# A change to a kernel

A Trainium2 kernel in raw Bass. Each change is traced through the code before it is run; then its result is given, and at the end why.

## The inputs

From the reference program:

~~~python
kernel_name = 'mk_dlrm_tower_d1_rec_r8_d43d44'
~~~

The reference program's inputs, by name, type and shape:

~~~text
r_bottom_output: float32 [512, 128]
ids: int32 [512, 26]
tbl_0: float32 [12500, 128]
tbl_1: float32 [125000, 128]
tbl_2: float32 [1000, 128]
tbl_3: float32 [1250, 128]
tbl_4: float32 [12500, 128]
tbl_5: float32 [12500, 128]
tbl_6: float32 [1000, 128]
tbl_7: float32 [1000, 128]
tbl_8: float32 [1000, 128]
tbl_9: float32 [1250, 128]
tbl_10: float32 [1250, 128]
tbl_11: float32 [12500, 128]
tbl_12: float32 [12500, 128]
tbl_13: float32 [1000, 128]
tbl_14: float32 [12500, 128]
tbl_15: float32 [1250, 128]
tbl_16: float32 [12500, 128]
tbl_17: float32 [12500, 128]
tbl_18: float32 [12500, 128]
tbl_19: float32 [1000, 128]
tbl_20: float32 [1000, 128]
tbl_21: float32 [1000, 128]
tbl_22: float32 [1000, 128]
tbl_23: float32 [1000, 128]
tbl_24: float32 [1000, 128]
tbl_25: float32 [1000, 128]
W_top1: float32 [479, 512]
b_top1: float32 [512]
W_top2: float32 [512, 256]
b_top2: float32 [256]
W_top3: float32 [256, 1]
~~~

## The kernel

This version passes the check below. Lines that stand in the diff are not repeated here, as marked.

~~~python
from contextlib import ExitStack
import concourse.bass as bass
from concourse import mybir
F32 = mybir.dt.float32
F32R = mybir.dt.float32r
BF16 = mybir.dt.bfloat16
I32 = mybir.dt.int32
ALU = mybir.AluOpType
ACT = mybir.ActivationFunctionType
P = 128
B = 512
D = 128
TILES = B // P
LAST = TILES - 1
VOCAB = [12500, 125000, 1000, 1250, 12500, 12500, 1000, 1000, 1000, 1250, 1250, 12500, 12500, 1000, 12500, 1250, 12500,
         12500, 12500, 1000, 1000, 1000, 1000, 1000, 1000, 1000]
NTAB = len(VOCAB)
NF = NTAB + 1
PAIRS = NF * (NF - 1) // 2
# ... lines 20 to 37 stand in the diff
PRODUCTS = P // PACK
PAIR = 2
PAIR_ROWS = (PAIR - 1) * SLOT + NF
IN_BANK = 8
BANKS = PRODUCTS // IN_BANK
PAIR_CHUNKS = 4
COLS = PAIR_CHUNKS
BLOCKS = -(-NF // COLS)
# ... lines 46 to 54 stand in the diff
        columns, end = (at + REACH - 1) % BLOCKS, at + REACH
        while at < end:
            quadrant, first = divmod(at, BLOCKS)
            stop = min(BLOCKS, first + end - at)
            pieces.append((quadrant, first, stop, columns))
            at += stop - first
    return pieces
PIECES = plan_pieces()
PLACED = []
for depth in range(max(sum(p[0] == q for p in PIECES) for q in range(PACK))):
    for quadrant in range(PACK):
        here = [p for p in PIECES if p[0] == quadrant][::-1]
        if depth < len(here):
            under = max((n for n, p in enumerate(PLACED) if p[0] == quadrant), default=None)
            PLACED.append((quadrant, min(here[depth][2] * COLS, NF), here[depth][3], under))
def pair_place(a, b):
    for row, col in ((a, b), (b, a)):
        for quadrant, first, stop, columns in PIECES:
            if columns == col // COLS and first <= row // COLS < stop:
# ... lines 74 to 85 stand in the diff
            steps.append((ends[word], LAST, 0))
            continue
        step = names[word[0]]
        steps.append((step, 0, int(word[1:])) if step == "onehot" else (step, int(word[1]), int(word[2:] or 0)))
# ... lines 90 to 117 stand in the diff
    return max(n for n, (step, u, q) in enumerate(TURNS) if u == t)
def build(nc, bottom, ids, ids_onehot, tables, w1_pairs, w1_bottom, b1, w2, b2, w3, out):
    ctx = ExitStack()
    with ctx:
        def sb(name, shape, dt=F32):
            return ctx.enter_context(nc.sbuf_tensor(name, shape, dt))
        def ps(name, shape, dt=F32):
            return ctx.enter_context(nc.psum_tensor(name, shape, dt))
        def sem(name):
# ... lines 127 to 134 stand in the diff
        hi = sb("hi", [TP, SPLITS, CHUNKS, D], F32R)
        lo = sb("lo", [TP, SPLITS, CHUNKS, D], F32R)
        pick = sb("pick", [TP, CHUNKS // 2, 2, B], F32R)
        bot = sb("bot", [P, TILES, D])
        emb = sb("emb", [P, 2, GATHERED, D])
        embT = sb("embT", [P, B, SLOT])
        botT = sb("botT", [P, B])
        pairs = sb("pairs", [P, PAIR_CHUNKS, B])
        w1p = sb("w1p", [P, PAIR_CHUNKS, H1])
        w1b = sb("w1b", [P, H1])
        w2s = sb("w2s", [P, N1, H2])
        w3s = sb("w3s", [P, N2])
        b1s = sb("b1s", [P, N1])
        b2s = sb("b2s", [P, N2])
        h1 = sb("h1", [P, 2, N1, P])
        h2 = sb("h2", [P, 2, N2, P])
        y = sb("y", [1, B])
# ... lines 152 to 166 stand in the diff
        s_sel = sem("s_sel")
        s_idmm = sem("s_idmm")
        s_first = [sem(f"s_first_{h}") for h in range(2)]
        s_bottom = sem("s_bottom")
        s_raw = [sem(f"s_raw_{b}") for b in range(RAWS)]
        s_w1 = sem("s_w1")
        s_w2 = sem("s_w2")
        s_gather = [[sem(f"s_gather_{t}_{q}") for q in range(QUADS)] for t in range(TILES)]
# ... lines 175 to 180 stand in the diff
        s_less = sem("s_less")
        s_hi = sem("s_hi")
        s_lo = sem("s_lo")
        s_pick = sem("s_pick")
        s_picked = sem("s_picked")
        s_turn = sem("s_turn")
        s_turnD = sem("s_turnD")
        s_turnA = sem("s_turnA")
        s_gram = sem("s_gram")
        s_pairD = sem("s_pairD")
        s_pairA = sem("s_pairA")
        s_h1mm = sem("s_h1mm")
        s_h1 = sem("s_h1")
        s_h2mm = sem("s_h2mm")
        s_h2 = sem("s_h2")
        s_ymm = sem("s_ymm")
        s_y = sem("s_y")
        s_last1mm = sem("s_last1mm")
        s_last1D = sem("s_last1D")
        s_last1A = sem("s_last1A")
        s_last2mm = sem("s_last2mm")
        s_last2D = sem("s_last2D")
        s_last2A = sem("s_last2A")
        s_out = sem("s_out")
        block = ctx.enter_context(nc.Block())
        def load_table(eng, k):
            f = ONEHOT_TABLES[k]
            src = tables[f].rearrange("(p c) d -> p c d", c=CHUNKS)
            whole = TP // 16 * 16
            eng.dma_start(raw[0:whole, k % RAWS], src[0:whole]).then_inc(s_raw[k % RAWS], 16)
            eng.dma_start(raw[whole:TP, k % RAWS], src[whole:TP]).then_inc(s_raw[k % RAWS], 16)
        def load_first_table(eng, step):
            src = split_chunks(tables[ONEHOT_TABLES[0]].rearrange("(p c) d -> p c d", c=CHUNKS), 0, step)
            dst = split_chunks(raw[:, 0], 0, step)
            whole = TP // 16 * 16
            eng.dma_start(dst[0:whole], src[0:whole]).then_inc(s_first[step], 16)
# ... lines 217 to 225 stand in the diff
            load_first_table(sp, 0)
            load_first_table(sp, 1)
            for k in range(1, ONEHOT):
                if k >= RAWS:
                    sp.wait_ge(s_lo, split_steps(k - RAWS, CHUNKS // 2 - 1))
                load_table(sp, k)
# ... lines 232 to 242 stand in the diff
            sp.wait_ge(s_y, TILES)
            sp.dma_start(out.rearrange("b o -> o b"), y[:]).then_inc(s_out, 16)
            sp.wait_ge(s_out, 16)
        @block.gpsimd
        def _(pool):
            nc.gpsimd.memset(ident[:], 0.0).then_inc(s_ident0, 1)
            nc.gpsimd.iota(rowid[:], [[1, CHUNKS // 2]], base=0, channel_multiplier=CHUNKS,
                           allow_small_or_imprecise_dtypes=True).then_inc(s_rowid, 1)
            pool.wait_ge(s_ident0, 1)
            nc.gpsimd.affine_select(out=ident[:], in_=ident[:], compare_op=ALU.not_equal, fill=1.0, base=0,
                                    pattern=[[-1, P]], channel_multiplier=1).then_inc(s_ident, 1)
            pool.wait_ge(s_idx, 16)
            for t in range(TILES):
# ... lines 256 to 262 stand in the diff
                            bass.IndirectOffsetOnAxis(ap=idx[:, t, f:f + 1], axis=0),
                        ).then_inc(s_gather[t][q], 16)
        def wait_emptied(eng, n):
            eng.wait_ge(s_turnD if BY_DVE[n] else s_turnA, BY_DVE[:n + 1].count(BY_DVE[n]))
        def wait_turns(eng, n):
            if True in BY_DVE[:n + 1]:
                eng.wait_ge(s_turnD, BY_DVE[:n + 1].count(True))
            eng.wait_ge(s_turnA, BY_DVE[:n + 1].count(False))
        @block.tensor
        def _(pe):
            def bank_free(n):
                if BEFORE[n] is not None:
                    wait_emptied(pe, BEFORE[n])
            def turn_bottom(n):
# ... lines 277 to 320 stand in the diff
                nc.tensor.matmul(acc, w1b[:, n * P:(n + 1) * P], botT[:, t * P:(t + 1) * P], start=True, stop=False)
            def layer1_pairs(acc, t, n):
                for c in range(PAIR_CHUNKS):
                    last = nc.tensor.matmul(acc, w1p[:, c, n * P:(n + 1) * P], pairs[:, c, t * P:(t + 1) * P],
                                            start=False, stop=(c == PAIR_CHUNKS - 1))
                return last
            def layer1(t, n):
                if n == 0:
                    if t == 0:
                        pe.wait_ge(s_w1, 16 * (PAIR_CHUNKS + 2))
                    pe.wait_ge(s_pairD, moved(DVE, t + 1))
# ... lines 332 to 339 stand in the diff
                if t == 0:
                    pe.wait_ge(s_w2, 48)
                pe.wait_ge(s_h1, N1 * (t + 1))
                if t:
                    pe.wait_ge(s_h2, N2 * t)
                    pe.wait_ge(s_y, t)
                for n in range(N2):
                    for k in range(N1):
                        last = nc.tensor.matmul(h2_ps[:, n, :], w2s[:, k, n * P:(n + 1) * P], h1[:, t % 2, k, :],
                                                start=(k == 0), stop=(k == N1 - 1))
                last.then_inc(s_h2mm, 1)
            def layer3(t):
                pe.wait_ge(s_h2, N2 * (t + 1))
                for k in range(N2):
                    last = nc.tensor.matmul(h2_ps[0:1, N2, :], w3s[:, k:k + 1], h2[:, t % 2, k, :],
                                            start=(k == 0), stop=(k == N2 - 1))
                last.then_inc(s_ymm, 1)
            def fill(bank, times):
# ... lines 358 to 364 stand in the diff
                nc.tensor.matmul(idb_ps[k % 2], sel[:, k, :], idval[:], start=True, stop=True).then_inc(s_idmm, 1)
            pe.wait_ge(s_sel, 1)
# ... lines 367 to 390 stand in the diff
                    layer2(t)
                if step == "layer3":
# ... lines 393 to 399 stand in the diff
                    layer1_bottom(last1[2], t, 2)
                if step == "last_layer1":
                    pe.wait_ge(s_pairD, moved(DVE, TILES))
                    pe.wait_ge(s_pairA, moved(SCALAR, TILES))
                    layer1_bottom(last1[3], t, 3)
                    for n in range(N1):
                        layer1_pairs(last1[n], t, n).then_inc(s_last1mm, 1)
                if step == "last_layer2":
                    for k in range(N1):
                        pe.wait_ge(s_last1A if k % 2 else s_last1D, k // 2 + 1)
                        for n in range(N2):
                            last = nc.tensor.matmul(last2[n], w2s[:, k, n * P:(n + 1) * P], h1[:, t % 2, k, :],
                                                    start=(k == 0), stop=(k == N1 - 1))
                            if k == N1 - 1:
                                last.then_inc(s_last2mm, 1)
                if step == "last_layer3":
                    for k in range(N2):
                        pe.wait_ge(s_last2A if k % 2 else s_last2D, 1)
                        last = nc.tensor.matmul(last3, w3s[:, k:k + 1], h2[:, t % 2, k, :],
# ... lines 419 to 443 stand in the diff
            return y[:].rearrange("o (m s t) -> o t s m", s=PACK, t=TILES)[:, t]
        @block.vector
        def _(dve):
            def one_hot(k, first, end):
                dve.wait_ge(s_less, k + 1)
                for c in range(first, end):
                    if k:
                        if c < CHUNKS // 2 - 1:
                            dve.wait_ge(s_picked, (k - 1) * (CHUNKS // 2 - 1) + c + 1)
                        else:
                            dve.wait_ge(s_turn, turn("onehot", 0, k - 1) + 1)
                    nc.vector.tensor_scalar(pick[:, c], idb[:, k % IDBS], rowid[:, c:c + 1], None,
                                            ALU.is_equal).then_inc(s_pick, 1)
            def low_parts(k, step=0):
# ... lines 458 to 470 stand in the diff
            one_hot(0, 0, 2)
            low_parts(0)
            one_hot(0, 2, 3)
# ... lines 474 to 483 stand in the diff
                    n = turn(step, t, i)
# ... lines 485 to 497 stand in the diff
                            dve.wait_ge(s_pairD, moved(DVE, t) + BY_ENGINE[t][DVE].index((s, PLACED[n][3])) + 1)
                        move_pair(nc.vector.tensor_copy, t, n, s, s_pairD)
                if step == "layer3" and t < LAST - 1:
                    dve.wait_ge(s_ymm, t + 1)
                    nc.vector.tensor_copy(y_place(t), h2_ps[0:1, N2, :].rearrange("o (s m) -> o s m", s=PACK)).then_inc(s_y, 1)
                if step == "last_layer1":
                    for n in range(0, N1, 2):
                        dve.wait_ge(s_last1mm, n + 1)
                        nc.vector.tensor_scalar(h1[:, t % 2, n, :], last1[n], b1s[:, n:n + 1], 0.0,
                                                ALU.add, ALU.max).then_inc(s_last1D, 1)
                if step == "last_layer2":
                    dve.wait_ge(s_last2mm, 1)
                    nc.vector.tensor_scalar(h2[:, t % 2, 0, :], last2[0], b2s[:, 0:1], 0.0,
                                            ALU.add, ALU.max).then_inc(s_last2D, 1)
                if step == "last_layer3":
                    dve.wait_ge(s_ymm, TILES)
                    nc.vector.tensor_copy(y_place(t), last3.rearrange("o (s m) -> o s m", s=PACK)).then_inc(s_y, 1)
        @block.scalar
        def _(act):
            act.dma_start(idrow[:], ids_onehot).then_inc(s_idrow, 16)
            act.wait_ge(s_zeros, 1)
            nc.scalar.copy(scratch[:], zeros[:, 0:1])
            def less(k):
                act.wait_ge(s_idmm, k + 1)
                if k >= IDBS:
                    act.wait_ge(s_pick, (k - IDBS + 1) * CHUNKS // 2)
                nc.scalar.copy(idb[:, k % IDBS, 0, :], idb_ps[k % 2])
                nc.scalar.activation(idb[:, k % IDBS, 1, :], idb_ps[k % 2], ACT.Copy,
                                     bias=-float(CHUNKS // 2)).then_inc(s_less, 1)
            def high_parts(k, step=0):
                if k >= SPLITS:
                    act.wait_ge(s_turn, turn("onehot", 0, k - SPLITS) + 1)
                if k == 0:
                    act.wait_ge(s_first[step], 32)
                else:
# ... lines 533 to 564 stand in the diff
                            act.wait_ge(s_pairA, moved(SCALAR, t) + BY_ENGINE[t][SCALAR].index((s, PLACED[n][3])) + 1)
# ... lines 566 to 571 stand in the diff
                        nc.scalar.activation(h2[:, t % 2, n, :], h2_ps[:, n, :], ACT.Relu,
                                             bias=b2s[:, n:n + 1]).then_inc(s_h2, 1)
                if step == "layer3" and t == LAST - 1:
                    act.wait_ge(s_ymm, t + 1)
                    nc.scalar.copy(y_place(t), h2_ps[0:1, N2, :].rearrange("o (s m) -> o s m", s=PACK)).then_inc(s_y, 1)
                if step == "last_layer1":
                    for n in range(1, N1, 2):
                        act.wait_ge(s_last1mm, n + 1)
                        nc.scalar.activation(h1[:, t % 2, n, :], last1[n], ACT.Relu,
                                             bias=b1s[:, n:n + 1]).then_inc(s_last1A, 1)
                if step == "last_layer2":
                    act.wait_ge(s_last2mm, 2)
                    nc.scalar.activation(h2[:, t % 2, 1, :], last2[1], ACT.Relu,
                                         bias=b2s[:, 1:2]).then_inc(s_last2A, 1)
def kernel(**inputs):
    import numpy as np
    import concourse.bacc as bacc
    from concourse.bass_utils import run_bass_kernel_spmd
    feature = [0] + [f + 1 for f in SLOT_TABLE[1:]]
    w1 = np.asarray(inputs["W_top1"])
    w1_pairs = np.zeros((P, PAIR_CHUNKS, H1), w1.dtype)
    for b in range(NF):
        for a in range(b):
            low, high = sorted((feature[a], feature[b]))
            quadrant, chunk, row = pair_place(a, b)
            w1_pairs[SLOT * quadrant + row, chunk] = w1[low * NF - low * (low + 1) // 2 + high - low - 1]
    laid = {
        "bottom": inputs["r_bottom_output"],
        "ids": inputs["ids"],
        "ids_onehot": np.asarray(inputs["ids"])[:, ONEHOT_TABLES].T,
        "w1_pairs": w1_pairs,
        "w1_bottom": w1[PAIRS:],
        "b1": np.asarray(inputs["b_top1"]).reshape(N1, P).T,
        "w2": inputs["W_top2"],
        "b2": np.asarray(inputs["b_top2"]).reshape(N2, P).T,
        "w3": np.asarray(inputs["W_top3"]).reshape(N2, P).T,
    }
    for f in range(NTAB):
        laid[f"tbl_{f}"] = inputs[f"tbl_{f}"]
    nc = bacc.Bacc("TRN2", target_bir_lowering=False, num_devices=1)
    arrays, aps = {}, {}
    for name, a in laid.items():
        a = np.ascontiguousarray(a)
        arrays[f"in_{name}"] = a
        aps[name] = nc.dram_tensor(f"in_{name}", a.shape, mybir.dt.from_np(a.dtype), kind="ExternalInput").ap()
    out = nc.dram_tensor("out_y", (B, 1), F32, kind="ExternalOutput").ap()
    build(nc, aps["bottom"], aps["ids"], aps["ids_onehot"], [aps[f"tbl_{f}"] for f in range(NTAB)], aps["w1_pairs"],
          aps["w1_bottom"], aps["b1"], aps["w2"], aps["b2"], aps["w3"], out)
    r = run_bass_kernel_spmd(nc, [arrays], core_ids=[0])
    return r.results[0]["out_y"]
~~~

## The check

Each version is built for the chip and then run in the instruction-level simulator with its race detector on. The run must end, and the outputs must be finite and agree with the reference within bounds. A version can fail by a data race, a semaphore race, a deadlock, NaN or inf, wrong values, a read of memory that it has not written, or a refusal by the build. The simulator fills memory that was never written with NaN and refuses most reads of bytes that still belong to an earlier tile. The race detector takes semaphore waits and drains, with what follows from them, as order. Queue order serves between TensorE's matmuls and transposes, except in the row-tile case below; on another engine it does not order a compute instruction's write after an earlier compute instruction's read, whatever the distance. It also counts as data races, when nothing orders them, two engines on one PSUM bank and 32-partition quadrant, reads included; two matmuls from different row tiles of one tiling mode into one bank and quadrant; and two Pool instructions in which different Q7 cores both read or both write the same 16 partitions, the cores being counted from each operand's start partition. A wait on an engine's compute instruction covers its earlier compute instructions. Most reads of SBUF or PSUM bytes last written under another tensor's name are refused, padding included.

## Change 1, to the kernel above

~~~diff
--- before.py
+++ after.py
@@ -20,18 +20,21 @@
 CHUNKS = 8
 TROWS = 1000
 TP = TROWS // CHUNKS
-ONEHOT = 10
+FULL = 10
+ONEHOT = 11
+LATE_TILES = 2
+HALVED = (0, 1)
 RAWS = 4
 IDBS = 3
 SPLITS = 3
 AHEAD = 2
-WARM = (4, 8)
-FILLS = ()
+WARM = (4, 3, 3)
+EARLY = 3
 ONEHOT_TABLES = [f for f in range(NTAB) if VOCAB[f] == TROWS][:ONEHOT]
 GATHER_TABLES = [f for f in range(NTAB) if f not in ONEHOT_TABLES]
 SLOT_TABLE = [None] + ONEHOT_TABLES + GATHER_TABLES
-GATHERED = len(GATHER_TABLES)
-FIRST_GATHERED = 1 + ONEHOT
+GATHERED = len(GATHER_TABLES) + ONEHOT - FULL
+FIRST_GATHERED = 1 + FULL
 QUADS = (GATHERED + 3) // 4
 SLOT = 32
 PACK = P // SLOT
@@ -46,9 +49,12 @@
 REACH = BLOCKS // 2 + 1
 H1, H2 = 512, 256
 N1, N2 = H1 // P, H2 // P
-def quad_slots(q):
+def quad_slots(t, q):
     first = FIRST_GATHERED + 4 * q
-    return range(first, min(first + 4, NF))
+    end = min(first + 4, NF)
+    if t >= LATE_TILES and q == 0:
+        first = 1 + ONEHOT
+    return range(first, end)
 def plan_pieces():
     pieces, at = [], 0
     for _ in range(BLOCKS):
@@ -74,12 +80,13 @@
                 return quadrant, col % COLS, row
 ORDER = """
     o0 o1 q00 o2 q01 o3 q02 o4 r0 q03 o5 q10 o6 q11 o7 o8 o9
-    q12 q13 g0 q20 q21 g1 q22 a00 a01 a02 q23 a03 g2 q30 b0 q31 a10 a11 a12 a13 q32 c0 b1
-    a20 c1 q33 a21 g3 a22 a23 zt b2 zh z1 z2 c2
+    q12 q13 g0 m00 l0 m01 g1 m10 q20 q21 m11 q22 a00 a01 a02 q23 a03 g2 m2 b0 q30 a10 a11 a12 a13 q31 c0 b1 q32
+    a20 c1 a21 q33 a22 g3 m3 a23 zt b2 zh z1 z2 c2
 """
 def plan():
     steps = []
-    names = {"o": "onehot", "r": "bottom", "q": "quad", "g": "gram", "a": "layer1", "b": "layer2", "c": "layer3", "f": "fill"}
+    names = {"o": "onehot", "r": "bottom", "q": "quad", "g": "gram", "m": "move", "l": "late",
+             "a": "layer1", "b": "layer2", "c": "layer3"}
     ends = {"zt": "last_turned_bottom", "zh": "last_h1_bottom", "z1": "last_layer1", "z2": "last_layer2"}
     for word in ORDER.split():
         if word in ends:
@@ -90,28 +97,40 @@
     return steps + [("last_layer3", LAST, 0)]
 STEPS = plan()
 TURNS = [s for s in STEPS if s[0] in ("bottom", "onehot", "quad")]
-TURN_BANKS, GRAM_BANKS = 2, 4
-FIRST_FILL = max(n for n, (step, t, i) in enumerate(TURNS) if step == "onehot" or t == 0) + 1
-BANK = [(n + TURN_BANKS) % (TURN_BANKS + GRAM_BANKS) if n < FIRST_FILL else n % TURN_BANKS for n in range(len(TURNS))]
+TURN_BANKS = (4, 5, 6, 7, 0, 1)
+QUAD_BANKS = {(1, 2): 1, (1, 3): 2,
+              (2, 0): 4, (2, 1): 5, (2, 2): 6, (2, 3): 4, (3, 0): 5, (3, 1): 4, (3, 2): 5, (3, 3): 4}
+IDB_BANK, LATE_BANK, H1_BANK, H1_TAIL_BANK, H2_BANK = 2, 3, 7, 5, 6
+FIRST_PRODUCTS, PRODUCTS_BANK = 4, 0
+BANK = [QUAD_BANKS.get((t, i), TURN_BANKS[n % len(TURN_BANKS)]) if step == "quad" else TURN_BANKS[n % len(TURN_BANKS)]
+        for n, (step, t, i) in enumerate(TURNS)]
 BEFORE = [max((m for m in range(n) if BANK[m] == BANK[n]), default=None) for n in range(len(TURNS))]
-QUADS_BY_DVE = ("q12", "q20", "q22", "q30", "q32", "q33")
+QUADS_BY_DVE = ("q12", "q20", "q22", "q30", "q31", "q32", "q33")
 BY_DVE = [step == "quad" and f"q{t}{i}" in QUADS_BY_DVE for step, t, i in TURNS]
 def share_pieces(t):
     last = len(PLACED) - 1
     dve = [(s, n) for s in (1, 0) for n in range(len(PLACED))]
-    if t < LAST:
-        dve.remove((1, last))
-        return dve, [(s, n) for n in range(len(PLACED)) for s in (2, 3)] + [(1, last)]
-    act = [(s, n) for s in (2, 3) for n in range(len(PLACED))]
-    act.remove((2, last))
-    return dve + [(2, last)], act
+    act = [(s, n) for n in range(len(PLACED)) for s in (2, 3)]
+    if t in (0, LAST):
+        return dve, act
+    dve.remove((1, last))
+    return dve, act + [(1, last)]
 BY_ENGINE = [share_pieces(t) for t in range(TILES)]
 DVE, SCALAR = 0, 1
-RELU_AFTER = 12
+RELU_AFTER = 6
+CUTS = {0: (20, 14), 1: (10, 10)}
+def pieces_of(engine, t, part):
+    pieces = list(enumerate(BY_ENGINE[t][engine]))
+    if t not in CUTS:
+        return pieces
+    cut = CUTS[t][engine]
+    return pieces[cut:] if part else pieces[:cut]
 def moved(engine, tiles):
     return sum(len(BY_ENGINE[t][engine]) for t in range(tiles))
 def moved_of(engine, t, s):
     return moved(engine, t) + max(k for k, piece in enumerate(BY_ENGINE[t][engine]) if piece[0] == s) + 1
+def columns(k):
+    return (0, LATE_TILES * P) if k == FULL - 1 else (0, B)
 def turn(step, t, i):
     return TURNS.index((step, t, i))
 def last_turn(t):
@@ -127,8 +146,8 @@
             return ctx.enter_context(nc.semaphore(name))
         idx = sb("idx", [P, TILES, NTAB], I32)
         idrow = sb("idrow", [ONEHOT, B], I32)
-        idval = sb("idval", [ONEHOT, B], F32R)
-        sel = sb("sel", [ONEHOT, ONEHOT, TP], F32R)
+        idval = sb("idval", [P, B], F32R)
+        sel = sb("sel", [P, ONEHOT, TP], F32R)
         idb = sb("idb", [TP, IDBS, 2, B])
         rowid = sb("rowid", [TP, CHUNKS // 2])
         raw = sb("raw", [TP, RAWS, CHUNKS, D])
@@ -152,15 +171,21 @@
         ident = sb("ident", [P, P])
         scratch = sb("scratch", [P, 1])
         zeros = sb("zeros", [P, B], BF16)
-        work_ps = ps("work_ps", [P, TURN_BANKS + GRAM_BANKS, 4, P])
-        gram_ps = work_ps[:, TURN_BANKS:, :, :].rearrange("p b m w -> p b (m w)")
-        pair_ps = gram_ps[:, :, 0:IN_BANK * PAIR * NF].rearrange("p b (m w) -> p b m w", w=PAIR * NF)
-        h1_ps = ps("h1_ps", [P, N1, P])
-        h2_ps = ps("h2_ps", [P, 4, P])
-        idb_ps = [h1_ps[0:TP, :, :].rearrange("p n b -> p (n b)"), h2_ps[0:TP, :, :].rearrange("p n b -> p (n b)")]
-        last1 = [work_ps[:, 0, 0, :], work_ps[:, 1, 0, :], h1_ps[:, 0, :], gram_ps[:, 0, 0:P]]
-        last2 = [work_ps[:, N1 + n, 0, :] for n in range(N2)]
-        last3 = gram_ps[0:1, 0, 0:P]
+        all_ps = ps("all_ps", [P, 8, 4, P])
+        h1_ps = all_ps[:, H1_BANK, :, :]
+        h2_ps = all_ps[:, H2_BANK, :, :]
+        def h1_at(t, n):
+            return all_ps[:, H1_TAIL_BANK, n, :] if t == LAST - 1 and n >= EARLY else h1_ps[:, n, :]
+        idb_ps = [all_ps[0:TP, IDB_BANK + n, :, :].rearrange("p n b -> p (n b)") for n in range(2)]
+        late_ps = all_ps[:, LATE_BANK, :, :].rearrange("p (k t) b -> p k (t b)", k=2)
+        def product_banks(t):
+            first = PRODUCTS_BANK if t else FIRST_PRODUCTS
+            return all_ps[:, first:first + BANKS, :, :].rearrange("p b m w -> p b (m w)")
+        def pair_ps(t):
+            return product_banks(t)[:, :, 0:IN_BANK * PAIR * NF].rearrange("p b (m w) -> p b m w", w=PAIR * NF)
+        last1 = [all_ps[:, bank, 0, :] for bank in (4, H1_BANK, H1_TAIL_BANK, 0)]
+        last2 = [all_ps[:, 1 + n, 0, :] for n in range(N2)]
+        last3 = all_ps[0:1, 3, 0, :]
         s_idx = sem("s_idx")
         s_idrow = sem("s_idrow")
         s_idval = sem("s_idval")
@@ -175,6 +200,10 @@
         s_zeros = sem("s_zeros")
         s_ident0 = sem("s_ident0")
         s_ident = sem("s_ident")
+        s_idzero = sem("s_idzero")
+        s_late = sem("s_late")
+        s_rest = sem("s_rest")
+        s_h1early = sem("s_h1early")
         s_rowid = sem("s_rowid")
         s_pad = sem("s_pad")
         s_clear = sem("s_clear")
@@ -217,9 +246,9 @@
             eng.dma_start(dst[whole:TP], src[whole:TP]).then_inc(s_first[step], 16)
         def split_chunks(buf, k, step):
             halves = buf.rearrange("p (h c) d -> p h c d", h=2)
-            return halves if k else halves[:, :, step * CHUNKS // 4:(step + 1) * CHUNKS // 4, :]
+            return halves if k not in HALVED else halves[:, :, step * CHUNKS // 4:(step + 1) * CHUNKS // 4, :]
         def split_steps(k, c):
-            return k + 2 if k else 1 + c // (CHUNKS // 4)
+            return 2 * k + 1 + c // (CHUNKS // 4) if k in HALVED else k + 1 + len(HALVED)
         @block.sync
         def _(sp):
             sp.dma_start(idx[:], ids.rearrange("(p t) f -> p t f", t=TILES)).then_inc(s_idx, 16)
@@ -232,11 +261,11 @@
                 if k == RAWS - 1:
                     sp.dma_start(bot[:], bottom.rearrange("(p t) d -> p t d", t=TILES)).then_inc(s_bottom, 16)
             for c in range(PAIR_CHUNKS):
-                sp.wait_ge(s_turn, turn("onehot", 0, ONEHOT - PAIR_CHUNKS - 1 + c) + 1)
+                sp.wait_ge(s_turn, turn("onehot", 0, FULL - PAIR_CHUNKS - 1 + c) + 1)
                 sp.dma_start(w1p[:, c], w1_pairs[:, c]).then_inc(s_w1, 16)
             sp.dma_start(w1b[:], w1_bottom).then_inc(s_w1, 16)
             sp.dma_start(b1s[:], b1).then_inc(s_w1, 16)
-            sp.wait_ge(s_gram, 1)
+            sp.wait_ge(s_gram, 2)
             sp.dma_start(w2s[:], w2.rearrange("(k p) n -> p k n", p=P)).then_inc(s_w2, 16)
             sp.dma_start(b2s[:], b2).then_inc(s_w2, 16)
             sp.dma_start(w3s[:], w3).then_inc(s_w2, 16)
@@ -256,7 +285,7 @@
                 for q in range(QUADS):
                     if t >= 2:
                         pool.wait_ge(s_turn, turn("quad", t - 2, q) + 1)
-                    for slot in quad_slots(q):
+                    for slot in quad_slots(t, q):
                         f = SLOT_TABLE[slot]
                         pool.indirect_dma_start(
                             emb[:, t % 2, slot - FIRST_GATHERED, :], None, tables[f],
@@ -277,44 +306,66 @@
                 bank_free(n)
                 pe.wait_ge(s_bottom, 16)
                 for t in range(TILES):
-                    last = nc.tensor.transpose(work_ps[:, BANK[n], t, :], bot[:, t, :], ident[:])
+                    last = nc.tensor.transpose(all_ps[:, BANK[n], t, :], bot[:, t, :], ident[:])
                 last.then_inc(s_turn, 1)
             def turn_quad(n, t, q):
                 bank_free(n)
-                slots = quad_slots(q)
+                slots = quad_slots(t, q)
+                if BANK[n] == IDB_BANK:
+                    pe.wait_ge(s_less, ONEHOT)
+                if t == 2:
+                    pe.wait_ge(s_pairD, moved(DVE, 1))
+                    pe.wait_ge(s_pairA, moved(SCALAR, 1))
                 pe.wait_ge(s_gather[t][q], 16 * len(slots))
                 for k, slot in enumerate(slots):
-                    last = nc.tensor.transpose(work_ps[:, BANK[n], k, :], emb[:, t % 2, slot - FIRST_GATHERED, :], ident[:])
+                    last = nc.tensor.transpose(all_ps[:, BANK[n], k, :], emb[:, t % 2, slot - FIRST_GATHERED, :], ident[:])
                 last.then_inc(s_turn, 1)
+            def select(acc, k, c, first, end):
+                for half in range(2):
+                    chunk = c + half * CHUNKS // 2
+                    nc.tensor.matmul(acc, hi[:, k % SPLITS, chunk, :], pick[:, c, half, first:end],
+                                     start=(c + half == 0), stop=False)
+                    last = nc.tensor.matmul(acc, lo[:, k % SPLITS, chunk, :], pick[:, c, half, first:end],
+                                            start=False, stop=(chunk == CHUNKS - 1))
+                return last
             def onehot(n, k):
                 bank_free(n)
-                acc = work_ps[:, BANK[n], :, :].rearrange("p t b -> p (t b)")
+                first, end = columns(k)
+                acc = all_ps[:, BANK[n], :, :].rearrange("p t b -> p (t b)")[:, first:end]
                 for c in range(CHUNKS // 2):
-                    if c == 0 or k == 0:
+                    if c == 0 or k in HALVED:
                         pe.wait_ge(s_lo, split_steps(k, c))
                     pe.wait_ge(s_pick, k * CHUNKS // 2 + c + 1)
-                    for half in range(2):
-                        chunk = c + half * CHUNKS // 2
-                        nc.tensor.matmul(acc, hi[:, k % SPLITS, chunk, :], pick[:, c, half, :],
-                                         start=(c + half == 0), stop=False)
-                        last = nc.tensor.matmul(acc, lo[:, k % SPLITS, chunk, :], pick[:, c, half, :],
-                                                start=False, stop=(chunk == CHUNKS - 1))
-                    if c < CHUNKS // 2 - 1:
+                    last = select(acc, k, c, first, end)
+                    if c < CHUNKS // 2 - 1 and k < FULL - 1:
                         last.then_inc(s_picked, 1)
                 last.then_inc(s_turn, 1)
+            def late():
+                pe.wait_ge(s_less, ONEHOT)
+                for k in range(FULL - 1, ONEHOT):
+                    for c in range(CHUNKS // 2):
+                        if k == FULL:
+                            pe.wait_ge(s_lo, split_steps(k, c))
+                            pe.wait_ge(s_pick, k * CHUNKS // 2 + c + 1)
+                        first = LATE_TILES * P if k == FULL - 1 else 0
+                        last = select(late_ps[:, k - FULL + 1, :], k, c, first, first + B - LATE_TILES * P)
+                last.then_inc(s_late, 1)
             def gram(t):
-                wait_turns(pe, max(last_turn(t), FIRST_FILL - 1))
+                wait_turns(pe, last_turn(t) if t else turn("onehot", 0, FULL - 1))
                 pe.wait_ge(s_pad, t + 1)
-                if t:
+                if t >= LATE_TILES:
+                    pe.wait_ge(s_rest, 1)
                     pe.wait_ge(s_pairD, moved(DVE, t))
                     pe.wait_ge(s_pairA, moved(SCALAR, t))
                 for m in range(PRODUCTS):
+                    if t == 1 and m == LATE_BANK * IN_BANK:
+                        pe.wait_ge(s_rest, 1)
                     b0 = t * P + m * PACK
                     at = m % IN_BANK * PAIR * NF
                     for left in (0, PAIR):
                         two = embT[:, b0 + left:b0 + left + PAIR, :]
                         last = nc.tensor.matmul(
-                            gram_ps[left * SLOT:left * SLOT + PAIR_ROWS, m // IN_BANK, at:at + PAIR * NF],
+                            product_banks(t)[left * SLOT:left * SLOT + PAIR_ROWS, m // IN_BANK, at:at + PAIR * NF],
                             two.rearrange("p b s -> p (b s)")[:, 0:PAIR_ROWS], two[:, :, 0:NF], start=True, stop=True)
                 last.then_inc(s_gram, 1)
             def layer1_bottom(acc, t, n):
@@ -332,8 +383,10 @@
                     pe.wait_ge(s_pairA, moved(SCALAR, t + 1))
                     if t:
                         pe.wait_ge(s_h1, N1 * t)
-                layer1_bottom(h1_ps[:, n, :], t, n)
-                last = layer1_pairs(h1_ps[:, n, :], t, n)
+                layer1_bottom(h1_at(t, n), t, n)
+                last = layer1_pairs(h1_at(t, n), t, n)
+                if t == LAST - 1 and n == EARLY - 1:
+                    last.then_inc(s_h1early, 1)
                 if n == N1 - 1:
                     last.then_inc(s_h1mm, 1)
             def layer2(t):
@@ -358,7 +411,7 @@
                 for _ in range(times):
                     nc.tensor.matmul(bank.rearrange("p n b -> p (n b)"), zeros[:, 0:P], zeros[:], start=True, stop=True)
             pe.wait_ge(s_zeros, 1)
-            fill(work_ps[:, 0], WARM[0])
+            fill(all_ps[:, 0], WARM[0])
             def spread_ids(k):
                 if k >= 2:
                     pe.wait_ge(s_less, k - 1)
@@ -367,24 +420,24 @@
             pe.wait_ge(s_idval, 1)
             for k in range(AHEAD):
                 spread_ids(k)
-            fill(work_ps[:, 0], WARM[1])
+            fill(all_ps[:, 0], WARM[1])
+            spread_ids(AHEAD)
+            fill(all_ps[:, 0], WARM[2])
             pe.wait_ge(s_ident, 1)
             for step, t, i in STEPS:
                 if step == "bottom":
                     turn_bottom(turn(step, t, i))
                 if step == "onehot":
-                    if i == 0:
-                        spread_ids(AHEAD)
                     if i % 2:
                         for k in range(i + AHEAD, min(i + AHEAD + 2, ONEHOT)):
                             spread_ids(k)
                     onehot(turn(step, t, i), i)
+                if step == "late":
+                    late()
                 if step == "quad":
                     turn_quad(turn(step, t, i), t, i)
                 if step == "gram":
                     gram(t)
-                if step == "fill":
-                    fill(h2_ps[:, :, :], FILLS[i])
                 if step == "layer1":
                     layer1(t, i)
                 if step == "layer2":
@@ -393,7 +446,8 @@
                     layer3(t)
                 if step == "last_turned_bottom":
                     wait_turns(pe, len(TURNS) - 1)
-                    for n in range(TURN_BANKS):
+                    pe.wait_ge(s_h1, N1 * (t - 1) + EARLY)
+                    for n in range(2):
                         layer1_bottom(last1[n], t, n)
                 if step == "last_h1_bottom":
                     pe.wait_ge(s_h1, N1 * t)
@@ -419,25 +473,29 @@
                                                 start=(k == 0), stop=(k == N2 - 1))
                     last.then_inc(s_ymm, 1)
         def move_turned(copy, n, step, t, i, done):
+            src = all_ps[:, BANK[n], :, :]
             if step == "quad":
-                slots = quad_slots(i)
-                src = work_ps[:, BANK[n], 0:len(slots), :].rearrange("p s b -> p b s")
+                slots = quad_slots(t, i)
+                src = src[:, 0:len(slots), :].rearrange("p s b -> p b s")
                 dst = embT[:, t * P:(t + 1) * P, slots[0]:slots[-1] + 1]
+            elif step == "onehot":
+                first, end = columns(i)
+                src, dst = src.rearrange("p a b -> p (a b)")[:, first:end], embT[:, first:end, 1 + i]
             else:
-                src = work_ps[:, BANK[n], :, :].rearrange("p a b -> p (a b)")
-                if step == "onehot":
-                    src = src.rearrange("p (b t) -> p t b", t=TILES)
-                    dst = embT[:, :, 1 + i].rearrange("p (t b) -> p t b", t=TILES)
-                else:
-                    copy(botT[:].rearrange("p (t s m) -> p t s m", t=TILES, s=PACK),
-                         src.rearrange("p (t m s) -> p t s m", t=TILES, s=PACK))
-                    dst = embT[:, :, 0]
+                src = src.rearrange("p a b -> p (a b)")
+                copy(botT[:].rearrange("p (t s m) -> p t s m", t=TILES, s=PACK),
+                     src.rearrange("p (t m s) -> p t s m", t=TILES, s=PACK))
+                dst = embT[:, :, 0]
             copy(dst, src).then_inc(done, 1)
+        def move_late(copy):
+            width = ONEHOT - FULL + 1
+            copy(embT[:, LATE_TILES * P:B, FULL:ONEHOT + 1],
+                 late_ps[:, 0:width, :].rearrange("p k b -> p b k")).then_inc(s_rest, 1)
         def move_pair(copy, t, n, s, done):
             quadrant, rows, block, under = PLACED[n]
             cols = min(COLS, NF - block * COLS)
             at = s % PAIR * NF + block * COLS
-            src = pair_ps[s * SLOT:s * SLOT + rows, :, :, at:at + cols]
+            src = pair_ps(t)[s * SLOT:s * SLOT + rows, :, :, at:at + cols]
             dst = pairs[quadrant * SLOT:quadrant * SLOT + rows, 0:cols, t * P + s * PRODUCTS:t * P + (s + 1) * PRODUCTS]
             copy(dst.rearrange("p g (k m) -> p g k m", k=BANKS), src.rearrange("p k m g -> p g k m")).then_inc(done, 1)
         def y_place(t):
@@ -458,13 +516,23 @@
                 dve.wait_ge(s_hi, split_steps(k, 0) + step)
                 nc.vector.tensor_tensor(split_chunks(lo[:, k % SPLITS], k, step), split_chunks(raw[:, k % RAWS], k, step),
                                         split_chunks(hi[:, k % SPLITS], k, step), ALU.subtract).then_inc(s_lo, 1)
+            def late_one_hot():
+                k = FULL
+                dve.wait_ge(s_less, k + 1)
+                dve.wait_ge(s_turn, turn("onehot", 0, FULL - 1) + 1)
+                for c in range(CHUNKS // 2):
+                    nc.vector.tensor_scalar(pick[:, c, :, 0:LATE_TILES * P], idb[:, k % IDBS, :, LATE_TILES * P:B], rowid[:, c:c + 1],
+                                            None, ALU.is_equal).then_inc(s_pick, 1)
             def pad(t):
                 nc.vector.memset(embT[:, t * P:(t + 1) * P, NF:SLOT], 0.0).then_inc(s_pad, 1)
             nc.vector.memset(zeros[:], 0.0).then_inc(s_zeros, 1)
+            nc.vector.memset(idval[:].bitcast(F32), 0.0).then_inc(s_idzero, 1)
             dve.wait_ge(s_ident, 1)
-            nc.vector.tensor_copy(sel[:], ident[0:ONEHOT, 0:ONEHOT].unsqueeze(2).to_broadcast([ONEHOT, ONEHOT, TP])).then_inc(s_sel, 1)
+            nc.vector.tensor_copy(sel[:], ident[:, 0:ONEHOT].unsqueeze(2).to_broadcast([P, ONEHOT, TP])).then_inc(s_sel, 1)
             dve.wait_ge(s_idrow, 16)
-            nc.vector.tensor_copy(idval[:], idrow[:]).then_inc(s_idval, 1)
+            dve.wait_ge(s_idzero, 1)
+            nc.vector.tensor_copy(idval[0:ONEHOT].rearrange("o (t p) -> o t p", t=TILES),
+                                  idrow[:].rearrange("o (p t) -> o t p", t=TILES)).then_inc(s_idval, 1)
             for c in range(PAIR_CHUNKS):
                 nc.vector.memset(pairs[:, c, :], 0.0).then_inc(s_clear, 1)
             dve.wait_ge(s_rowid, 1)
@@ -474,10 +542,20 @@
             low_parts(0, 1)
             one_hot(0, 3, CHUNKS // 2)
             for step, t, i in STEPS:
-                if step == "onehot" and i + 1 < ONEHOT:
+                if step == "onehot" and i == 0:
+                    one_hot(1, 0, 2)
+                    low_parts(1)
+                    one_hot(1, 2, 3)
+                    low_parts(1, 1)
+                    one_hot(1, 3, CHUNKS // 2)
+                elif step == "onehot" and i + 1 < FULL:
                     one_hot(i + 1, 0, 1)
                     low_parts(i + 1)
                     one_hot(i + 1, 1, CHUNKS // 2)
+                elif step == "onehot" and FULL < ONEHOT:
+                    low_parts(FULL)
+                    late_one_hot()
+                if step == "onehot":
                     if i == 2:
                         pad(0)
                 if step in ("bottom", "onehot", "quad"):
@@ -485,13 +563,13 @@
                     if BY_DVE[n]:
                         dve.wait_ge(s_turn, n + 1)
                         move_turned(nc.vector.tensor_copy, n, step, t, i, s_turnD)
-                if step == "gram":
-                    if t == 0:
-                        for later in range(1, TILES):
-                            pad(later)
-                        dve.wait_ge(s_clear, PAIR_CHUNKS)
+                if step == "gram" and t == 0:
+                    for later in range(1, TILES):
+                        pad(later)
+                    dve.wait_ge(s_clear, PAIR_CHUNKS)
+                if step == "move":
                     dve.wait_ge(s_gram, t + 1)
-                    for k, (s, n) in enumerate(BY_ENGINE[t][DVE]):
+                    for k, (s, n) in pieces_of(DVE, t, i):
                         if s not in (0, 1):
                             dve.wait_ge(s_pairA, moved_of(SCALAR, t, s))
                         elif PLACED[n][3] is not None:
@@ -533,32 +611,41 @@
                     act.wait_ge(s_raw[k % RAWS], 32 * (k // RAWS + (1 if k % RAWS else 0)))
                 nc.scalar.copy(split_chunks(hi[:, k % SPLITS], k, step),
                                split_chunks(raw[:, k % RAWS], k, step)).then_inc(s_hi, 1)
-            def relu1(t):
-                act.wait_ge(s_h1mm, t + 1)
-                for n in range(N1):
-                    nc.scalar.activation(h1[:, t % 2, n, :], h1_ps[:, n, :], ACT.Relu,
+            def relu1(t, first=0, end=N1):
+                if end < N1:
+                    act.wait_ge(s_h1early, 1)
+                else:
+                    act.wait_ge(s_h1mm, t + 1)
+                for n in range(first, end):
+                    nc.scalar.activation(h1[:, t % 2, n, :], h1_at(t, n), ACT.Relu,
                                          bias=b1s[:, n:n + 1]).then_inc(s_h1, 1)
             less(0)
             high_parts(0)
+            less(1)
             high_parts(0, 1)
-            less(1)
+            less(2)
             high_parts(1)
+            high_parts(1, 1)
             for step, t, i in STEPS:
                 if step == "onehot" and i + AHEAD < ONEHOT:
-                    less(i + AHEAD)
+                    if i:
+                        less(i + AHEAD)
                     high_parts(i + AHEAD)
                 if step in ("bottom", "onehot", "quad"):
                     n = turn(step, t, i)
                     if not BY_DVE[n]:
                         act.wait_ge(s_turn, n + 1)
                         move_turned(nc.scalar.copy, n, step, t, i, s_turnA)
-                if step == "gram":
+                if step == "late":
+                    act.wait_ge(s_late, 1)
+                    move_late(nc.scalar.copy)
+                if step == "move":
                     if t == 0:
                         act.wait_ge(s_clear, PAIR_CHUNKS)
                     act.wait_ge(s_gram, t + 1)
-                    for k, (s, n) in enumerate(BY_ENGINE[t][SCALAR]):
+                    for k, (s, n) in pieces_of(SCALAR, t, i):
                         if t == LAST and k == RELU_AFTER:
-                            relu1(t - 1)
+                            relu1(t - 1, EARLY)
                         if s not in (2, 3):
                             act.wait_ge(s_pairD, moved_of(DVE, t, s))
                         elif PLACED[n][3] is not None:
@@ -566,6 +653,8 @@
                         move_pair(nc.scalar.copy, t, n, s, s_pairA)
                 if step == "layer1" and i == N1 - 1 and t < LAST - 1:
                     relu1(t)
+                if step == "layer1" and i == EARLY - 1 and t == LAST - 1:
+                    relu1(t, 0, EARLY)
                 if step == "layer2":
                     act.wait_ge(s_h2mm, t + 1)
                     for n in range(N2):
~~~

### Trace

1. The diff in order.
   - Constants: `FULL = 10`, `ONEHOT = 11`, `LATE_TILES = 2`, `HALVED`; `GATHERED` stays 16, `FIRST_GATHERED` stays 11.
   - `quad_slots(t, q)` drops slot 11 for t ≥ 2.
   - `ORDER` gains move and late steps; the unused fill step name goes.
   - Bank tables, `share_pieces`, `CUTS`, `columns` are altered or new.
   - `idval`, `sel` grow to 128 partitions; one PSUM tensor `all_ps` has 8 banks.
   - New semaphores are `s_idzero`, `s_late`, `s_rest`, `s_h1early`.
   - `split_chunks`/`split_steps`, DMA waits and the gather loop change.
   - PE gets `select`, `late`, and altered gram and layer1; eviction gets `move_late`.
   - DVE gets `late_one_hot` and the permuted `idval`; ACT gets split relu1 and a new less order.

2. Feature layout. VOCAB holds 12 tables of 1000, so 11 are one-hot and 15 gathered; `SLOT_TABLE` has 27 entries. Slot 11 is `ONEHOT_TABLES[10]`, gathered for tiles 0 and 1 (slots 11..14) and computed late for tiles 2 and 3 (gather slots 12..14, wait 48 = 16·3). `idval` is written `"o (p t) -> o t p"`, so one-hot columns are already t-major. The copy to `embT[:, first:end, 1 + i]` needs no permutation, matching `bot`'s (p t) load.

3. New partitions of `idval` and `sel`: who writes rows 11..127? The memset through `bitcast(F32)` zeroes them, `s_idzero` orders the copy after it, and `sel` comes from `ident[:, 0:ONEHOT]`, zero there. PE waits `s_idval` and `s_sel`. The bytes are defined. Those of `idval` are written as F32 and read as F32R; the Trainium skill does not say that the build objects.

4. Split counters. `s_hi`/`s_lo` order: k=0 gives 1,2; k=1 gives 3,4; k=2 gives 5; k=10 gives 13. `split_steps(1,3)` = 4, `split_steps(2,c)` = 5, `split_steps(10,c)` = 13. All agree. For raw slots, k=10 waits `s_lo` ≥ `split_steps(6)` = 9 before load; `s_raw[2]` waits 32·3 = 96 for loads 2, 6, 10.

5. Id spreading. PE issues k=0,1,2 first, then 3,4 at i=1, up to 9,10 at i=7. ACT issues less 0,1,2, then `less(i+2)` for i=1..8. Does PE stall on itself? `spread_ids(4)` needs `s_less` 3, done before ACT's loop; `spread_ids(6)` before o3 needs `less(4)`, at ACT step o2. `spread_ids(10)` needs `less(8)`, at step o6, before o7. No cycle. `less(10)` waits `s_pick` 32, meaning `one_hot(7)`, the previous reader of idb slot 1.

6. `pick` is a single buffer. `one_hot(9)` uses `s_picked` up to 27 = 9·3, from k=0..8. `late_one_hot` writes columns 0:256 after turn o9, whose selects read columns 0:256; `late` for k=9 reads columns 256:512, which nobody overwrites. `s_pick` reaches 44, as `late` asks. `hi`/`lo` for k=9 sit in slot 0 and for k=10 in slot 1, freed by turn o7, which `high_parts(10)` waits for.

7. `late` in bank 3. It waits `s_less` ≥ 11, so ACT's last read of `idb_ps[1]` is done. Table 9 uses columns 0..255, table 10 columns 256..511. The second group's `start=True` clears written bits of the bank after the first group has finished; the PSUM page of the Trainium skill states that bits, not data, are cleared, so table 9's sums survive. `move_late` shapes are [P,256,2] on both sides, to slots 10 and 11.

8. Turn banks by hand: o0:4, o1:5, q00:6, o2:7, q01:0, o3:1, q02:4, o4:5, r0:6, q03:7, o5:0, q10:1, o6:4, q11:5, o7:6, o8:7, o9:0, q12:1, q13:2, q20:4, q21:5, q22:6, q23:4, q30:5, q31:4, q32:5, q33:4. Each predecessor comes from `BEFORE`. q13 in bank 2 waits `s_less` 11, so id reads have ended.

9. Products. gram(0) uses banks 4..7 after `s_turnA` ≥ 17, which empties o6, q11, o7, o8. gram(1) uses 0..3: o9 was evicted, q12 by `s_turnD` ≥ 1, q13 by `s_turnA` ≥ 18, and bank 3 at m=24 behind `s_rest`. Can q20 overwrite tile 0's products in bank 4? `if t == 2` waits both `moved(…, 1)`. gram(2) and gram(3) wait the previous tile's moves and `s_rest`, which also covers embT slots 10, 11.

10. Pieces: 7 blocks plus 3 wraps make 10, so 20 per engine at t=0 and 3, 19 and 21 at t=1 and 2. `CUTS[0]` gives DVE all 20 at once and ACT 14 + 6. ACT's moved `(1, last)` waits `moved_of(DVE, t, 1)`, 9 pieces into the tile, within DVE's first 10; both engines therefore never read quadrant 1 together.

11. The tower's banks. h1 in bank 7: a00 waits tile 0's moves. h2 in bank 6: q22 was there, and g2's `wait_turns` through q23 requires `s_turnD` ≥ 3. a23 goes to bank 5: q32 was emptied under g3's wait for all turns.

12. The split relu. `s_h1early` rises on a22; ACT makes 3 relus (`s_h1` = 11), then in m3 after 6 pieces waits `s_h1mm` 3. PE issues a23 right after g3, so no cycle. Step zt writes banks 4 and 7 after all turns and `s_h1` ≥ 11, so bank 7 is read out. zh waits 12 before bank 5, where a23's result lay. Bank 0 and last2/last3 (1, 2, 3) follow the wait for all moves.

13. Queues late in the order: PE b1 needs `s_y` 1; DVE reaches c0 after m2, q30, q31, all issued earlier on PE. q31 needs q23's ACT eviction, before m2. q33 needs q31's eviction. No loop of waits appears.

14. Space: `sel` grows 500 bytes per partition; the large tensors total near 198,000 bytes against about 212,992. PSUM is exactly 8 banks. Module function `columns` is shadowed only by locals inside functions.

15. Weighing: no fault was found. The riskiest new access is gram(1) writing bank 3 while ACT may still read late sums, closed by `if t == 1 and m == LATE_BANK * IN_BANK: pe.wait_ge(s_rest, 1)`. The remaining doubt is the F32 memset of an F32R operand. The forecast is a pass.

Verdict before the run: it passes the check (chance of passing: 83 in 100).

### Result

The version passed the check. It also gave the right result on a Trainium2 chip.

## Why change 1 passed

A near version failed with a data race:

~~~text
PsumBankConflict: PSUM bank conflict (core 0): PE WRITE(all_ps) and the earlier Activation READ(all_ps) both use PSUM bank 7, partitions 0-31, and nothing orders them: the earlier instruction is Activation instruction #136 and engine PE is only synchronized with Activation instructions through #133.
Prior Instruction I-1689 : ACT Activation out=[dt.float32@h1_set+256:[[1024, 128], [1, 128]]] in=[dt.float32@all_ps_set+3840:[[4096, 128], [1, 128]], dt.float32@b1s_set+2:[[4, 128], [1, 1]], 1, 0] func=ActivationFunctionType.Relu  update:S[s_h1]++1
[cut]
~~~

From that version to this one:

~~~diff
--- before.py
+++ after.py
@@ -101,5 +101,5 @@
 QUAD_BANKS = {(1, 2): 1, (1, 3): 2,
               (2, 0): 4, (2, 1): 5, (2, 2): 6, (2, 3): 4, (3, 0): 5, (3, 1): 4, (3, 2): 5, (3, 3): 4}
-IDB_BANK, LATE_BANK, H1_BANK, H2_BANK = 2, 3, 7, 6
+IDB_BANK, LATE_BANK, H1_BANK, H1_TAIL_BANK, H2_BANK = 2, 3, 7, 5, 6
 FIRST_PRODUCTS, PRODUCTS_BANK = 4, 0
 BANK = [QUAD_BANKS.get((t, i), TURN_BANKS[n % len(TURN_BANKS)]) if step == "quad" else TURN_BANKS[n % len(TURN_BANKS)]
@@ -175,4 +175,6 @@
         h1_ps = all_ps[:, H1_BANK, :, :]
         h2_ps = all_ps[:, H2_BANK, :, :]
+        def h1_at(t, n):
+            return all_ps[:, H1_TAIL_BANK, n, :] if t == LAST - 1 and n >= EARLY else h1_ps[:, n, :]
         idb_ps = [all_ps[0:TP, IDB_BANK + n, :, :].rearrange("p n b -> p (n b)") for n in range(2)]
         late_ps = all_ps[:, LATE_BANK, :, :].rearrange("p (k t) b -> p k (t b)", k=2)
@@ -182,5 +184,5 @@
         def pair_ps(t):
             return product_banks(t)[:, :, 0:IN_BANK * PAIR * NF].rearrange("p b (m w) -> p b m w", w=PAIR * NF)
-        last1 = [all_ps[:, bank, 0, :] for bank in (4, 5, H1_BANK, 0)]
+        last1 = [all_ps[:, bank, 0, :] for bank in (4, H1_BANK, H1_TAIL_BANK, 0)]
         last2 = [all_ps[:, 1 + n, 0, :] for n in range(N2)]
         last3 = all_ps[0:1, 3, 0, :]
@@ -382,6 +384,6 @@
                     if t:
                         pe.wait_ge(s_h1, N1 * t)
-                layer1_bottom(h1_ps[:, n, :], t, n)
-                last = layer1_pairs(h1_ps[:, n, :], t, n)
+                layer1_bottom(h1_at(t, n), t, n)
+                last = layer1_pairs(h1_at(t, n), t, n)
                 if t == LAST - 1 and n == EARLY - 1:
                     last.then_inc(s_h1early, 1)
@@ -445,4 +447,5 @@
                 if step == "last_turned_bottom":
                     wait_turns(pe, len(TURNS) - 1)
+                    pe.wait_ge(s_h1, N1 * (t - 1) + EARLY)
                     for n in range(2):
                         layer1_bottom(last1[n], t, n)
@@ -615,5 +618,5 @@
                     act.wait_ge(s_h1mm, t + 1)
                 for n in range(first, end):
-                    nc.scalar.activation(h1[:, t % 2, n, :], h1_ps[:, n, :], ACT.Relu,
+                    nc.scalar.activation(h1[:, t % 2, n, :], h1_at(t, n), ACT.Relu,
                                          bias=b1s[:, n:n + 1]).then_inc(s_h1, 1)
             less(0)
~~~

The place where this could most easily have broken is the split relu of tile 2. After a22 raises `s_h1early`, ScalarE runs `relu1(t, 0, EARLY)` on blocks n = 0 to 2 (columns 0 to 383) of bank 7, while TensorE goes on through g3 to a23.

Nothing makes a23 wait for those relus: `pe.wait_ge(s_h1, N1 * t)` stands only under `n == 0`. The near version wrote a23 to `h1_ps[:, n, :]`, also bank 7.

Its message shows ScalarE reading `all_ps` at 3840 = 7·512 + 2·128, which is bank 7, n = 2, and writing `h1` at 256, which is n = 2 in buffer 0. The message does not name the TensorE instruction. It is likely a23, the first TensorE write to bank 7 after that relu could start.

The rule comes from the message and the PSUM page of the Trainium skill: two engines on one bank and quadrant collide, even at disjoint columns.

Here `h1_at` sends a23 to bank 5. q32 was there, and g3's `wait_turns` covers its eviction. `last1` moves its second accumulator to bank 7, so zt gains `pe.wait_ge(s_h1, N1 * (t - 1) + EARLY)`, that is 11: the three early relus have then finished. zh waits for 12 before it writes bank 5, whose last reader is the relu of a23.

The trace in hindsight. The forecast was right. Steps 11 and 12 decided it: they put a23 in bank 5 behind g3's wait for all turns, and zt's write of bank 7 behind `s_h1` ≥ 11. They did not say that a23 in bank 7 would meet the early relus, and step 15 ranked gram(1) on bank 3 as riskiest instead. The result settles the open doubt of steps 3 and 15: the memset of `idval[:].bitcast(F32)` was accepted by the build and the run.

To carry over. When an eviction is split so that it starts before the last matmul into its PSUM bank, check that every later TensorE write goes to another bank or quadrant or waits for those reads; disjoint columns do not help. When an accumulator moves to another bank, recheck that bank's later writers too.
